# A change to a kernel

A Trainium2 kernel in Tile for eight cores. Each change is traced through the code before it is run; then its result is given, and at the end why.

## The reference

~~~python
import numpy as np
import jax
import jax.numpy as jnp
def _softmax(x, axis=-1):
    return jax.nn.softmax(x, axis=axis)
def _gelu(x):
    return jax.nn.gelu(x, approximate=True)
def _silu(x):
    return jax.nn.silu(x)
def _sigmoid(x):
    return jax.nn.sigmoid(x)
def _layernorm(x, axis=-1, eps=1e-05):
    m = jnp.mean(x, axis=axis, keepdims=True)
    v = jnp.var(x, axis=axis, keepdims=True)
    return (x - m) / jnp.sqrt(v + eps)
def _scatter_add(tgt, idx, src, axis=0):
    return tgt.at[idx].add(src)
def _segment_sum(src, seg, n):
    return jax.ops.segment_sum(src, seg, n)
kernel_name = 'mk_prb_d1_jaxref_r8_367c42'
def setup_float32(seed: int=0):
    np.random.seed(seed)
    _w = jnp.asarray
    def _L0_attn_setup():
        import jax, jax.numpy as jnp
        import numpy as np
        EMBED_DIM = 128
        NUM_HEADS = 16
        D_K = EMBED_DIM // NUM_HEADS
        B, T = (4, 256)
        key = jax.random.key(0)
        k_x, k_wqkv, k_wo = jax.random.split(key, 3)
        x = jax.random.normal(k_x, (B, T, EMBED_DIM), dtype=jnp.float32)
        std = np.sqrt(2.0 / EMBED_DIM).astype(np.float32)
        W_qkv = jax.random.normal(k_wqkv, (EMBED_DIM, 3 * EMBED_DIM), dtype=jnp.float32) * std
        b_qkv = jnp.zeros((3 * EMBED_DIM,), dtype=jnp.float32)
        W_o = jax.random.normal(k_wo, (EMBED_DIM, EMBED_DIM), dtype=jnp.float32) * std
        b_o = jnp.zeros((EMBED_DIM,), dtype=jnp.float32)
        return {'x': x, 'W_qkv': W_qkv, 'b_qkv': b_qkv, 'W_o': W_o, 'b_o': b_o}
    _L0_attn_in = _L0_attn_setup()
    def _L0_ffn_setup():
        import jax, jax.numpy as jnp
        import numpy as np
        B, S, D, F, E, K = (2, 256, 128, 256, 8, 2)
        key = jax.random.key(0)
        ks = jax.random.split(key, 5)
        scale = 0.02
        return {'x': jax.random.normal(ks[0], (B, S, D), dtype=jnp.float32), 'Wg': jax.random.normal(ks[1], (E, D), dtype=jnp.float32) * scale, 'W1': jax.random.normal(ks[2], (E, F, D), dtype=jnp.float32) * scale, 'W2': jax.random.normal(ks[3], (E, F, D), dtype=jnp.float32) * scale, 'W3': jax.random.normal(ks[4], (E, D, F), dtype=jnp.float32) * scale}
    _L0_ffn_in = _L0_ffn_setup()
    _d = {'L0_attn_x': _L0_attn_in['x'], 'L0_attn_W_qkv': _L0_attn_in['W_qkv'], 'L0_attn_b_qkv': _L0_attn_in['b_qkv'], 'L0_attn_W_o': _L0_attn_in['W_o'], 'L0_attn_b_o': _L0_attn_in['b_o'], 'L0_ffn_Wg': _L0_ffn_in['Wg'], 'L0_ffn_W1': _L0_ffn_in['W1'], 'L0_ffn_W2': _L0_ffn_in['W2'], 'L0_ffn_W3': _L0_ffn_in['W3']}
    _x0 = _d['L0_attn_x']
    _d['L0_attn_x'] = jax.random.normal(jax.random.fold_in(jax.random.key(0), 1), (4, 512, 128), dtype=_x0.dtype)
    del _x0
    return _d
def reference_float32(L0_attn_x, L0_attn_W_qkv, L0_attn_b_qkv, L0_attn_W_o, L0_attn_b_o, L0_ffn_Wg, L0_ffn_W1, L0_ffn_W2, L0_ffn_W3):
    def _L0_attn_ref(x, W_qkv, b_qkv, W_o, b_o):
        import jax, jax.numpy as jnp
        import numpy as np
        EMBED_DIM = 128
        NUM_HEADS = 16
        D_K = EMBED_DIM // NUM_HEADS
        B, T = (4, 256)
        Bsz, Tlen, D = x.shape
        qkv = x @ W_qkv + b_qkv
        q, k, v = jnp.split(qkv, 3, axis=-1)
        def heads(t):
            return t.reshape(Bsz, Tlen, NUM_HEADS, D_K).transpose(0, 2, 1, 3)
        q, k, v = (heads(q), heads(k), heads(v))
        scores = jnp.einsum('bhqd,bhkd->bhqk', q, k) / jnp.sqrt(jnp.float32(D_K))
        causal = jnp.tril(jnp.ones((Tlen, Tlen), dtype=bool))
        scores = jnp.where(causal[None, None], scores, -jnp.inf)
        attn = jax.nn.softmax(scores, axis=-1)
        out = jnp.einsum('bhqk,bhkd->bhqd', attn, v)
        out = out.transpose(0, 2, 1, 3).reshape(Bsz, Tlen, D)
        return out @ W_o + b_o
    def _L0_ffn_ref(x, Wg, W1, W2, W3):
        import jax, jax.numpy as jnp
        import numpy as np
        B, S, D, F, E, K = (2, 256, 128, 256, 8, 2)
        k = K
        scores = jnp.einsum('bsd,ed->bse', x, Wg)
        topk_scores, topk_idx = jax.lax.top_k(scores, k)
        topk_probs = jax.nn.softmax(topk_scores, axis=-1)
        h1 = jnp.einsum('bsd,efd->bsef', x, W1)
        h2 = jnp.einsum('bsd,efd->bsef', x, W2)
        hidden = jax.nn.silu(h1) * h2
        expert_out = jnp.einsum('bsef,edf->bsed', hidden, W3)
        onehot = jax.nn.one_hot(topk_idx, scores.shape[-1], dtype=x.dtype)
        gating = jnp.einsum('bsk,bske->bse', topk_probs, onehot)
        return jnp.einsum('bse,bsed->bsd', gating, expert_out)
    x = L0_attn_x
    xn = _layernorm(x, axis=-1)
    x = x + _L0_attn_ref(xn, L0_attn_W_qkv, L0_attn_b_qkv, L0_attn_W_o, L0_attn_b_o) + _L0_ffn_ref(xn, L0_ffn_Wg, L0_ffn_W1, L0_ffn_W2, L0_ffn_W3)
    return x
_drawn_inputs = setup_float32
def setup_float32(seed=0):
    import zlib
    import numpy as np
    out = dict(_drawn_inputs(seed))
    spreads = {'L0_attn_b_qkv': (0.0, 0.1), 'L0_attn_b_o': (0.0, 0.345)}
    factors = {'L0_ffn_Wg': 8.0, 'L0_ffn_W1': 8.0, 'L0_ffn_W2': 8.0, 'L0_ffn_W3': 8.0}
    for name, (base, spread) in spreads.items():
        noise = np.random.default_rng([zlib.crc32(name.encode()), seed]).standard_normal(out[name].shape)
        drawn = base * np.exp(spread * noise) if base else spread * noise
        out[name] = jnp.asarray(drawn.astype(out[name].dtype))
    for name, factor in factors.items():
        out[name] = (out[name] * factor).astype(out[name].dtype)
    return out
def setup_inputs():
    return {k: jnp.asarray(v).astype(jnp.bfloat16) for k, v in setup_float32(0).items()}
def reference(**inputs):
    out = reference_float32(**{k: v.astype(jnp.float32) for k, v in inputs.items()})
    return jax.tree.map(lambda v: v.astype(jnp.bfloat16), out)
~~~

## The kernel

This version passes the check below.

~~~python
import ml_dtypes
import numpy as np
import concourse.bass as bass
from concourse import mybir
from concourse.kernels.custom_comms.operand import get_peer_info
from concourse.libnrt import ArmIdentity, TRN2_NUM_CORES_PER_NODE
BF = mybir.dt.bfloat16
F32 = mybir.dt.float32
I32 = mybir.dt.int32
ACT = mybir.ActivationFunctionType
ALU = mybir.AluOpType
AX = mybir.AxisListType
ENG = mybir.EngineType
T, D, H, DK, E, F = 512, 128, 16, 8, 8, 256
NEG = -1.0e30
SCALE = float(DK) ** -0.5
SUM_LO, SUM_HI = 1.0e-18, 1.0e18
N_ARMS = 4 * TRN2_NUM_CORES_PER_NODE
def input_shard_spec():
    return {
        "L0_attn_x": (("core_a", "core_b"), None, None),
    }
def _chip(arm):
    first = int(arm) // 8 * 8
    cores = [ArmIdentity(k, n=N_ARMS) for k in range(first, first + 8)]
    return [c.pa for c in sorted(cores, key=lambda c: c.logical % 8)]
def _engines(src, dst):
    return get_peer_info(src, dst).peer_dma_mask.bit_count()
def _constants():
    iota = np.tile(np.arange(8, dtype=np.float32), (128, 1))
    hmx = np.zeros((128, 8, 64), np.float32)
    hmx[np.arange(128), (np.arange(128) // DK) % 8, :] = 1.0
    k = np.arange(128)[:, None, None]
    p = np.arange(2)[None, :, None]
    i = np.arange(64)[None, None, :]
    keep = (k <= 2 * i + p).astype(np.float32).reshape(128, 128)
    q = np.arange(128)[:, None, None]
    k = np.arange(256)[None, None, :]
    tri = np.where(k > 2 * q + p, NEG, 0.0).astype(np.float32)
    cb = np.concatenate([keep, iota], axis=1)
    return cb, hmx, tri
def kernel(tc, ins, outs):
    nc = tc.nc
    x = ins["L0_attn_x"]
    wqkv, bqkv = ins["L0_attn_W_qkv"], ins["L0_attn_b_qkv"]
    wo, bo = ins["L0_attn_W_o"], ins["L0_attn_b_o"]
    wg, w1, w2, w3 = ins["L0_ffn_Wg"], ins["L0_ffn_W1"], ins["L0_ffn_W2"], ins["L0_ffn_W3"]
    out = outs[0]
    cb_np, hmx_np, tri_np = _constants()
    cb_d = nc.inline_tensor(cb_np.astype(ml_dtypes.bfloat16), name="const_cb")
    hmx_d = nc.inline_tensor(hmx_np.astype(ml_dtypes.bfloat16), name="const_hm")
    tri_d = nc.inline_tensor(tri_np.astype(ml_dtypes.bfloat16), name="const_tri")
    with (
        tc.sbuf_pool(name="sb", bufs=1) as sb,
        tc.psum_pool(name="ps", bufs=2) as ps,
        tc.psum_pool(name="ms", bufs=3) as ms,
        tc.psum_pool(name="ps1", bufs=1) as ps1,
        nc.allow_low_precision(reason="bf16 operands"),
    ):
        order = tc.manual_schedule(engines={ENG.PE, ENG.DVE, ENG.Activation, ENG.Pool})
        order.__enter__()
        x_sb = sb.tile([128, 4, D], BF, name="x_sb")
        wqkv_sb = sb.tile([128, 384], BF, name="wqkv_sb")
        hmx = sb.tile([128, 8, 64], BF, name="hmx")
        cbt = sb.tile([128, 136], BF, name="cbt")
        xq = sb.tile([128, 2, 2, D], BF, name="xq")
        w1T = sb.tile([128, 1, E * F], BF, name="w1T")
        w2T = sb.tile([128, 1, E * F], BF, name="w2T")
        w3T = sb.tile([128, 2, E * D], BF, name="w3T")
        wo_sb = sb.tile([128, D], BF, name="wo_sb")
        bo_sb = sb.tile([1, D], BF, name="bo_sb")
        tri = sb.tile([128, 2, 256], BF, name="tri")
        nc.sync.dma_start(out=x_sb[:, 0:2], in_=x[0, 0:256].rearrange("(j p) d -> p j d", p=128))
        nc.scalar.preload_act_table_set("natural_log_exp_and_others")
        nc.scalar.dma_start(out=wqkv_sb[:], in_=wqkv[:, :])
        nc.sync.dma_start(out=x_sb[:, 2:4], in_=x[0, 256:512].rearrange("(j p) d -> p j d", p=128))
        nc.sync.dma_start(out=hmx[:], in_=hmx_d[:, :, :])
        nc.sync.dma_start(out=cbt[:], in_=cb_d[:, :])
        nc.sync.dma_start_transpose(out=w1T[:], in_=w1.rearrange("e f d -> (e f) d"))
        nc.sync.dma_start_transpose(out=w2T[:], in_=w2.rearrange("e f d -> (e f) d"))
        nc.sync.dma_start_transpose(out=w3T[:], in_=w3.rearrange("e d f -> (e d) f"))
        nc.sync.dma_start(out=tri[:], in_=tri_d[:, :, :])
        iota = cbt[:, 128:136]
        keep2 = cbt[:, 0:128].rearrange("k (p i) -> k p i", p=2)
        ident = sb.tile([128, 128], BF, name="ident")
        center = sb.tile([128, 128], BF, name="center")
        nc.vector.memset(ident[:], 0.0)
        nc.gpsimd.affine_select(
            out=ident[:], in_=ident[:], compare_op=ALU.not_equal, fill=1.0, base=0, pattern=[[-1, 128]],
            channel_multiplier=1,
        )
        zero = sb.tile([128, 512], BF, name="zero")
        nc.vector.memset(zero[:], 0.0)
        eps = sb.tile([128, 1], F32, name="eps")
        nc.vector.memset(eps[:], 1e-5)
        ones = sb.tile([128, 128], BF, name="ones")
        nc.vector.memset(ones[:], 1.0)
        pid = nc.vector.partition_id()
        par = nc.vector.snap(pid % 2, min_val=0, max_val=1)
        bqv = sb.tile([128, 2], BF, name="bqv")
        nc.gpsimd.dma_start(out=bqv[:], in_=bqkv.rearrange("(s p) -> p s", s=3)[:, 0::2])
        wg_sb = sb.tile([8, D], BF, name="wg_sb")
        nc.gpsimd.dma_start(out=wg_sb[:], in_=wg[:, :])
        nc.gpsimd.dma_start(
            out=xq[:].rearrange("q a c d -> q a (c d)"), in_=x[0].rearrange("(a q c) d -> q a (c d)", a=2, c=2)
        )
        nc.gpsimd.dma_start(out=wo_sb[:], in_=wo[:, :])
        nc.gpsimd.dma_start(out=bo_sb[:], in_=bo[:].rearrange("(o d) -> o d", o=1))
        P = sb.tile([128, 4, H, 4, 64], BF, name="P")
        vaug = sb.tile([128, 4, H, DK + 1], BF, name="vaug")
        recv = sb.tile([128, 4, 2, 2, D], BF, name="recv")
        bq = sb.tile([128, 1], F32, name="bq")
        bv = sb.tile([128, 128], BF, name="bv")
        KT = sb.tile([128, 512], BF, name="KT")
        selv = sb.tile([128, 64], BF, name="selv")
        nc.vector.tensor_copy(
            selv[:].unsqueeze(2), ident[:].rearrange("p (i c) -> p i c", c=2)[:, :, bass.ds(par, 1)]
        )
        nc.vector.tensor_scalar(center[:], ident[:], -1.0 / D, None, op0=ALU.add)
        nc.gpsimd.memset(vaug[:, :, :, DK : DK + 1], 1.0)
        nc.gpsimd.tensor_copy(bq[:], bqv[:, 0:1])
        nc.gpsimd.tensor_copy(bv[:], bqv[:, 1:2].to_broadcast([128, 128]))
        nc.gpsimd.memset(P[:, 1, :, 0, :], 0.0)
        bank = ps1.tile([128, 512], F32, name="bank")
        av = bank[:, 0:288].rearrange("p (a h d) -> p a h d", a=2, h=H)
        av0 = nc.tensor.matmul(
            bank[:], lhsT=zero[:, 0:128], rhs=zero[:], start=True, stop=False, skip_group_check=True,
        )
        def after(ins, first):
            tc.add_manual_dep(
                ins.ins, first.ins.name,
                mybir.DependencyInfo(mybir.DependencyClass.NoSync, mybir.DependencyReason.DATA),
                reason="psum group order",
            )
        def accumulate(dst, first, lhsT, rhs):
            m = nc.tensor.matmul(dst, lhsT=lhsT, rhs=rhs, start=False, stop=False, skip_group_check=True)
            after(m, first)
        def spin(n, w=224):
            for _ in range(n):
                accumulate(bank[:, 288 : 288 + w], av0, zero[:, 0:128], zero[:, 0:w])
        spin(7)
        st = sb.tile([128, 4, 6], F32, name="st")
        mv = sb.tile([128, 4, 2], F32, name="mv")
        lnv = sb.tile([128, 4], F32, name="lnv")
        rstd = sb.tile([128, 4], F32, name="rstd")
        rsb = sb.tile([128, 4], BF, name="rsb")
        def stats(a):
            for j in (2 * a, 2 * a + 1):
                nc.vector.bn_stats(st[:, j, :], x_sb[:, j, :])
            for j in (2 * a, 2 * a + 1):
                nc.vector.bn_aggr(mv[:, j, :], st[:, j, :])
        def inverse_std(a):
            two = slice(2 * a, 2 * a + 2)
            nc.scalar.activation(lnv[:, two], mv[:, two, 1], ACT.Ln, bias=eps[:])
            return two
        rT = sb.tile([128, 4, 128], BF, name="rT")
        xro = sb.tile([128, 2, 128], BF, name="xro")
        xoT = sb.tile([128, 2, 128], BF, name="xoT")
        rso = sb.tile([128, 2, 128], BF, name="rso")
        rsk = sb.tile([128, 4, 128], BF, name="rsk")
        wc = sb.tile([128, 384], BF, name="wc")
        wcq = ms.tile([128, 128], F32, name="wcq", tag="ms")
        rtp0 = ms.tile([128, 2, 128], BF, name="rtp0", tag="ms")
        rbp0 = ms.tile([128, 128], F32, name="rbp0", tag="ms")
        wck = ps.tile([128, 256], F32, name="wck", tag="sc")
        k0 = ps.tile([128, 256], F32, name="k0", tag="sc")
        def flip_x(a, dst):
            for f in range(2):
                nc.tensor.transpose(dst[:, f, :], x_sb[:, 2 * a + f, :], ident[:])
        def mine(dst, src):
            nc.vector.tensor_copy(
                dst.rearrange("p (f i) -> p f i", f=2).unsqueeze(3),
                src.rearrange("p f (i c) -> p f i c", c=2)[:, :, :, bass.ds(par, 1)],
            )
        qT = sb.tile([128, 256], BF, name="qT")
        QE = sb.tile([128, 8, 4, 64], BF, name="QE")
        def scale_q(a, q):
            dst = qT[:, 128 * a : 128 * a + 128]
            nc.vector.tensor_tensor(dst, q, rso[:, a, :], op=ALU.mult)
        def bias_q(a):
            dst = qT[:, 128 * a : 128 * a + 128]
            nc.vector.tensor_scalar(dst, dst, bq[:], SCALE, op0=ALU.add, op1=ALU.mult)
        def expand_q(t, eng=nc.vector):
            eng.tensor_tensor(
                QE[:, :, t, :], qT[:, 64 * t : 64 * t + 64].unsqueeze(1).to_broadcast([128, 8, 64]), hmx[:],
                op=ALU.mult,
            )
        keep = sb.tile([128, 64], BF, name="keep")
        def scores(j, t, between=None):
            scale = rstd[:, j : j + 1] if t < 2 else 1.0
            s = ps.tile([128, 2, 8, 64], F32, name="s", tag="sc")
            for r in range(2):
                rows = slice(64 * r, 64 * r + 64)
                nc.tensor.matmul(
                    s[:, r, :, :], lhsT=KT[rows, 128 * j : 128 * j + 128], rhs=QE[rows, :, t, :],
                    start=True, stop=True,
                )
            if between is not None:
                between()
            nc.scalar.activation(
                P[:, j, :, t, :], s[:].rearrange("p r h i -> p (r h) i"), ACT.Exp, scale=scale
            )
        def mask(j, eng=nc.vector):
            eng.tensor_tensor(
                P[:, j, :, j, :], P[:, j, :, j, :], keep[:].unsqueeze(1).to_broadcast([128, H, 64]), op=ALU.mult
            )
        def attend(a, j):
            for h in range(H):
                accumulate(
                    av[:, a, h, :], av0, P[:, j, h, 2 * a : 2 * a + 2, :].rearrange("p t i -> p (t i)"),
                    vaug[:, j, h, :],
                )
        rs = sb.tile([128, 2, H], F32, name="rs")
        rcp = sb.tile([128, 2, H], F32, name="rcp")
        at = sb.tile([128, 2, H, DK], BF, name="at")
        fine = sb.tile([128, 2, 2, H], F32, name="fine")
        good = sb.tile([128, 2, H], BF, name="good")
        def normalize():
            nc.vector.tensor_copy(rs[:], av[:, :, :, DK])
            nc.vector.reciprocal(rcp[:], rs[:])
            nc.vector.tensor_tensor(
                at[:], av[:, :, :, 0:DK], rcp[:].unsqueeze(3).to_broadcast([128, 2, H, DK]), op=ALU.mult
            )
        atT = sb.tile([128, 2, 128], BF, name="atT")
        xr = sb.tile([128, 2, D], F32, name="xr")
        def turn():
            atp = ms.tile([128, 2, 128], BF, name="atp", tag="ms")
            for a in range(2):
                nc.tensor.transpose(atp[:, a, :], at[:, a, :, :].rearrange("p h d -> p (h d)"), ident[:])
            nc.vector.tensor_copy(atT[:], atp[:])
        xoc = sb.tile([128, 2, D], F32, name="xoc")
        def residual():
            t = ms.tile([128, D], F32, name="cst", tag="ms")
            nc.tensor.matmul(t[:], lhsT=ones[0:1, :], rhs=bo_sb[:], start=True, stop=False)
            nc.tensor.matmul(t[:], lhsT=bv[:], rhs=wo_sb[:], start=False, stop=True)
            nc.vector.tensor_tensor(
                xoc[:].unsqueeze(2), t[:].unsqueeze(1).unsqueeze(1).to_broadcast([128, 2, 1, D]),
                xq[:, :, bass.ds(par, 1), :], op=ALU.add,
            )
        def project():
            yo = ms.tile([128, 2, D], F32, name="yo", tag="ms")
            for a in range(2):
                nc.tensor.matmul(yo[:, a, :], lhsT=atT[:, a, :], rhs=wo_sb[:], start=True, stop=True)
            nc.vector.tensor_tensor(xr[:], yo[:], xoc[:], op=ALU.add)
        wgT = sb.tile([128, 8], BF, name="wgT")
        wgc = sb.tile([128, 2, 8], BF, name="wgc")
        gate = sb.tile([128, 2, 8], BF, name="gate")
        rsn = sb.tile([128, 2], F32, name="rsn")
        m8 = sb.tile([128, 2, 8], F32, name="m8")
        i8 = sb.tile([128, 2, 8], mybir.dt.uint32, name="i8")
        i8f = sb.tile([128, 2, 2], F32, name="i8f")
        dm = sb.tile([128, 2], F32, name="dm")
        e2 = sb.tile([128, 2], F32, name="e2")
        pr = sb.tile([128, 2, 2], F32, name="pr")
        pick = sb.tile([128, 2, 2, 8], F32, name="pick")
        rslo = sb.tile([128, 4], BF, name="rslo")
        def gating_scores():
            gps = ms.tile([128, 3, 8], F32, name="gps", tag="ms")
            for a in range(2):
                for k in range(2):
                    nc.tensor.matmul(gps[:, a, :], lhsT=xro[:, a, :], rhs=wgc[:, k, :], start=k == 0, stop=k == 1)
                for f in range(2):
                    for k, part in enumerate((rsb, rslo)):
                        nc.tensor.matmul(
                            gps[64 * f : 64 * f + 64, 2, a : a + 1], lhsT=selv[:],
                            rhs=part[:, 2 * a + f : 2 * a + f + 1], start=k == 0, stop=k == 1,
                        )
            return gps
        def gating_steps(gps):
            for a in range(2):
                nc.vector.max(m8[:, a, :], gps[:, a, :])
            nc.vector.tensor_copy(rsn[:], gps[:, 2, 0:2])
            yield
            nc.vector.tensor_tensor(dm[:], m8[:, :, 1], m8[:, :, 0], op=ALU.subtract)
            for a in range(2):
                nc.vector.max_index(i8[:, a, :], m8[:, a, :], gps[:, a, :])
            yield
            nc.vector.tensor_tensor(dm[:], dm[:], rsn[:], op=ALU.mult)
            nc.vector.tensor_copy(i8f[:], i8[:, :, 0:2])
            yield
        def gating_exp():
            nc.scalar.activation(e2[:], dm[:], ACT.Exp)
        def weight_steps():
            nc.vector.tensor_scalar(pr[:, :, 0], e2[:], 1.0, None, op0=ALU.add)
            nc.vector.tensor_tensor(
                pick[:], iota.unsqueeze(1).unsqueeze(1).to_broadcast([128, 2, 2, 8]),
                i8f[:].unsqueeze(3).to_broadcast([128, 2, 2, 8]), op=ALU.is_equal,
            )
            yield
            nc.vector.reciprocal(pr[:, :, 0], pr[:, :, 0])
            yield
            nc.vector.tensor_tensor(pr[:, :, 1], pr[:, :, 0], e2[:], op=ALU.mult)
            yield
            nc.vector.tensor_tensor(pick[:], pick[:], pr[:].unsqueeze(3).to_broadcast([128, 2, 2, 8]), op=ALU.mult)
            yield
            nc.vector.tensor_tensor(gate[:], pick[:, :, 0, :], pick[:, :, 1, :], op=ALU.add)
        xe = sb.tile([128, E, 2, 128], BF, name="xe")
        def gate_x(half):
            gb = ms.tile([128, 4, 2, 128], BF, name="gb", tag="ms")
            for n in range(4):
                for a in range(2):
                    e = 4 * half + n
                    nc.tensor.transpose(gb[:, n, a, :], gate[:, a, e : e + 1].to_broadcast([128, 128]), ident[:])
            nc.vector.tensor_tensor(
                xe[:, 4 * half : 4 * half + 4, :, :], gb[:], xoT[:].unsqueeze(1).to_broadcast([128, 4, 2, 128]),
                op=ALU.mult,
            )
        def exp_std(dst, two):
            nc.scalar.activation(dst[:, two], lnv[:, two], ACT.Exp, scale=-0.5)
        stats(0)
        flip_x(0, rtp0)
        spin(1)
        nc.tensor.matmul(wcq[:], lhsT=center[:], rhs=wqkv_sb[:, 0:128], start=True, stop=True)
        nc.tensor.matmul(wck[:], lhsT=center[:], rhs=wqkv_sb[:, 128:384], start=True, stop=True)
        nc.scalar.copy(rT[:, 0:2, :], rtp0[:])
        two = inverse_std(0)
        exp_std(rsb, two)
        nc.scalar.copy(wc[:, 128:384], wck[:])
        exp_std(rstd, two)
        mine(xro[:, 0, :], rT[:, 0:2, :])
        nc.vector.tensor_copy(wc[:, 0:128], wcq[:])
        spin(1)
        rtp1 = ms.tile([128, 2, 128], BF, name="rtp1", tag="ms")
        flip_x(1, rtp1)
        for f in range(2):
            nc.tensor.matmul(
                rbp0[:, 64 * f : 64 * f + 64], lhsT=rsb[:, f : f + 1].to_broadcast([128, 128]), rhs=selv[:],
                start=True, stop=True,
            )
        for j in (2, 3):
            nc.vector.bn_stats(st[:, j, :], x_sb[:, j, :])
        nc.scalar.copy(rT[:, 2:4, :], rtp1[:])
        q0 = ms.tile([128, 128], F32, name="q0", tag="ms")
        nc.tensor.matmul(q0[:], lhsT=wc[:, 0:128], rhs=xro[:, 0, :], start=True, stop=True)
        nc.tensor.matmul(k0[:], lhsT=wc[:, 128:256], rhs=rT[:, 0:2, :], start=True, stop=True)
        nc.vector.tensor_copy(rso[:, 0, :], rbp0[:])
        for j in (2, 3):
            nc.vector.bn_aggr(mv[:, j, :], st[:, j, :])
        two = inverse_std(1)
        nc.scalar.copy(KT[:, 0:256], k0[:])
        exp_std(rsb, two)
        exp_std(rstd, two)
        nc.gpsimd.tensor_tensor(rslo[:], rstd[:], rsb[:], op=ALU.subtract)
        nc.gpsimd.memset(P[:, 3, :, 2, :], 0.0)
        k1 = ms.tile([128, 256], F32, name="k1", tag="ms")
        nc.tensor.matmul(k1[:], lhsT=wc[:, 128:256], rhs=rT[:, 2:4, :], start=True, stop=True)
        spin(4)
        scale_q(0, q0[:])
        mine(xro[:, 1, :], rT[:, 2:4, :])
        nc.vector.tensor_copy(keep[:].unsqueeze(1), keep2[:, bass.ds(par, 1), :])
        bias_q(0)
        def spread_keys(a):
            t = ms.tile([128, 2, 128], BF, name=f"rbp{a}", tag="ms")
            for f in range(2):
                j = 2 * a + f
                nc.tensor.transpose(t[:, f, :], rsb[:, j : j + 1].to_broadcast([128, 128]), ident[:])
            return t
        q1 = ms.tile([128, 144], F32, name="q1", tag="ms")
        rbp1 = spread_keys(1)
        nc.tensor.matmul(q1[:, 128:136], lhsT=wg_sb[:], rhs=ident[0:8, 0:8], start=True, stop=True)
        expand_q(0)
        nc.vector.tensor_copy(wgT[:], q1[:, 128:136])
        scores(0, 0)
        nc.tensor.matmul(q1[:, 136:144], lhsT=center[:], rhs=wgT[:], start=True, stop=True)
        nc.vector.tensor_copy(rsk[:, 2:4, :], rbp1[:])
        expand_q(1)
        nc.vector.tensor_copy(wgc[:, 0, :], q1[:, 136:144])
        mine(rso[:, 1, :], rsk[:, 2:4, :])
        nc.vector.tensor_tensor(wgc[:, 1, :], q1[:, 136:144], wgc[:, 0, :], op=ALU.subtract)
        spin(2)
        scores(0, 1)
        nc.tensor.matmul(q1[:, 0:128], lhsT=wc[:, 0:128], rhs=xro[:, 1, :], start=True, stop=True)
        nc.vector.tensor_tensor(KT[:, 256:512], k1[:], rsk[:, 2:4, :].rearrange("p f k -> p (f k)"), op=ALU.mult)
        scale_q(1, q1[:, 0:128])
        gps = gating_scores()
        steps = gating_steps(gps)
        bias_q(1)
        next(steps)
        next(steps)
        next(steps)
        scores(1, 1, gating_exp)
        expand_q(2)
        mask(0, nc.gpsimd)
        xc = ms.tile([128, 256], F32, name="xc", tag="ms")
        nc.tensor.matmul(xc[:], lhsT=center[:], rhs=xro[:].rearrange("p a i -> p (a i)"), start=True, stop=True)
        vps = ms.tile([128, 4, H, DK], F32, name="vps", tag="ms")
        for j in range(4):
            nc.tensor.matmul(vps[:, j, :, :], lhsT=rT[:, j, :], rhs=wc[:, 256:384], start=True, stop=True)
        spin(3)
        scores(2, 2)
        rbp2 = spread_keys(0)
        steps = weight_steps()
        next(steps)
        nc.vector.tensor_tensor(
            xoT[:].rearrange("p a i -> p (a i)"), xc[:], rso[:].rearrange("p a i -> p (a i)"), op=ALU.mult
        )
        next(steps)
        expand_q(3)
        next(steps)
        nc.vector.tensor_copy(rsk[:, 0:2, :], rbp2[:])
        next(steps)
        nc.vector.tensor_tensor(
            KT[:, 0:256], KT[:, 0:256], rsk[:, 0:2, :].rearrange("p f k -> p (f k)"), op=ALU.mult
        )
        for _ in steps:
            pass
        nc.vector.tensor_tensor(
            vaug[:, :, :, 0:DK], vps[:], rstd[:].unsqueeze(2).unsqueeze(3).to_broadcast([128, 4, H, DK]), op=ALU.mult
        )
        mask(1, nc.gpsimd)
        spin(3)
        scores(3, 3)
        gate_x(0)
        scores(0, 2)
        gate_x(1)
        mask(2, nc.gpsimd)
        mask(3, nc.gpsimd)
        nc.gpsimd.memset(recv[:], 0.0)
        def first(a, quad):
            h1 = ps.tile([128, 4, 2, 128], F32, name="h1", tag="sc")
            for n in range(4):
                for s in range(2):
                    nc.tensor.matmul(
                        h1[:, n, s, :], lhsT=w1T[:, 0, (8 * quad + 2 * n + s) * 128 : (8 * quad + 2 * n + s + 1) * 128], rhs=xoT[:, a, :], start=True, stop=True
                    )
            return h1
        def silu(h1, lo, hi):
            sl = sb.tile([128, hi - lo, 2, 128], BF, name="sl", bufs=6)
            nc.scalar.activation(sl[:], h1[:, lo:hi], ACT.Silu)
            return sl
        def second(a, pair, h2=None):
            if h2 is None:
                h2 = ms.tile([128, 2, 2, 128], F32, name="h2", tag="ms")[:]
            for n in range(2):
                for s in range(2):
                    e = 2 * pair + n
                    nc.tensor.matmul(
                        h2[:, n, s, :], lhsT=w2T[:, 0, (2 * e + s) * 128 : (2 * e + s + 1) * 128], rhs=xe[:, e, a, :], start=True, stop=True
                    )
            return h2
        def hidden(sl, h2, eng=nc.vector):
            hid = sb.tile([128, 2, 2, 128], BF, name="hid", bufs=8)
            eng.tensor_tensor(hid[:], sl, h2, op=ALU.mult)
            return hid
        def third(a, pair, hid):
            for n in range(2):
                for s in range(2):
                    accumulate(accs[a], starts[a], hid[:, n, s, :], w3T[:, s, (2 * pair + n) * D : (2 * pair + n + 1) * D])
        kept = {}
        def keep_second(a, pair):
            h2 = second(a, pair)
            kept[a, pair] = sb.tile([128, 2, 2, 128], BF, name=f"h2_{a}{pair}")
            nc.vector.tensor_copy(kept[a, pair][:], h2)
        sl, hid, h1 = {}, {}, {}
        def hide(a, pair, eng=nc.vector):
            hid[a, pair] = hidden(
                sl[a, pair // 2][:, 2 * (pair % 2) : 2 * (pair % 2) + 2], kept[a, pair][:], eng
            )
        scores(1, 2)
        attend(0, 0)
        residual()
        scores(0, 3)
        keep_second(0, 0)
        keep_second(0, 1)
        scores(1, 3)
        attend(0, 1)
        keep_second(0, 2)
        scores(2, 3)
        nc.scalar.preload_act_table_set("silu_and_others")
        keep_second(0, 3)
        attend(1, 0)
        h1[0, 0] = first(0, 0)
        sl[0, 0] = silu(h1[0, 0], 0, 4)
        attend(1, 1)
        h1[0, 1] = first(0, 1)
        sl[0, 1] = silu(h1[0, 1], 0, 4)
        keep_second(1, 0)
        attend(1, 3)
        attend(1, 2)
        keep_second(1, 1)
        normalize()
        h1[1, 0] = first(1, 0)
        sl[1, 0] = silu(h1[1, 0], 0, 4)
        hide(0, 0)
        hide(0, 1, nc.gpsimd)
        nc.gpsimd.tensor_scalar(fine[:, 0], rs[:], SUM_LO, None, op0=ALU.is_ge)
        nc.gpsimd.tensor_scalar(fine[:, 1], rs[:], SUM_HI, None, op0=ALU.is_le)
        nc.gpsimd.tensor_tensor(good[:], fine[:, 0], fine[:, 1], op=ALU.mult)
        cnt = sb.tile([1, 1], I32, name="cnt")
        cntf = sb.tile([1, 1], F32, name="cntf")
        accs = [bank[:, 0:128], None]
        starts = [
            nc.tensor.matmul(
                accs[0], lhsT=zero[:, 0:128], rhs=zero[:, 0:128], start=True, stop=False, skip_group_check=True
            ),
            None,
        ]
        third(0, 0, hid[0, 0])
        turn()
        h1[1, 1] = first(1, 1)
        hide(0, 2)
        hide(0, 3, nc.gpsimd)
        project()
        third(0, 1, hid[0, 1])
        sla = silu(h1[1, 1], 0, 2)
        slb = silu(h1[1, 1], 2, 4)
        h2l = ps.tile([128, 2, 2, 2, 128], F32, name="h2l", tag="sc")
        for pair in (2, 3):
            second(1, pair, h2l[:, pair - 2])
        hide(1, 0)
        hide(1, 1, nc.gpsimd)
        cps = ms.tile([1, 32], F32, name="cps", tag="ms")
        nc.tensor.matmul(cps[:], lhsT=ones[:, 0:1], rhs=good[:].rearrange("p a h -> p (a h)"), start=True, stop=True)
        third(0, 2, hid[0, 2])
        third(0, 3, hid[0, 3])
        accs[1] = ms.tile([128, D], F32, name="acc", tag="ms")[:]
        starts[1] = nc.tensor.matmul(
            accs[1], lhsT=zero[:, 0:128], rhs=zero[:, 0:128], start=True, stop=False, skip_group_check=True
        )
        third(1, 0, hid[1, 0])
        hid[1, 2] = hidden(sla[:], h2l[:, 0])
        third(1, 2, hid[1, 2])
        third(1, 1, hid[1, 1])
        nc.vector.tensor_reduce(cntf[:], cps[:], axis=AX.X, op=ALU.add)
        hid[1, 3] = hidden(slb[:], h2l[:, 1])
        nc.vector.tensor_copy(cnt[:], cntf[:])
        third(1, 3, hid[1, 3])
        order.__exit__(None, None, None)
        count = nc.values_load(
            cnt[0:1, 0:1], min_val=0, max_val=4096,
        )
        with tc.If(count < 2 * H * 128):
            with tc.For_i(0, 8, 1) as hh:
                qs = sb.tile([128, 256], BF, name="qs")
                nc.vector.tensor_copy(
                    qs[:].unsqueeze(1), QE[:, bass.ds(hh, 1), :, :].rearrange("p h t i -> p h (t i)")
                )
                for g in range(2):
                    rows = slice(64 * g, 64 * g + 64)
                    for a in range(2):
                        n = 2 * a + 2
                        sf = ps.tile([128, 2, 256], F32, name="sf", tag="sc")
                        nc.tensor.matmul(
                            sf[:, 0 : a + 1].rearrange("q a k -> q (a k)"),
                            lhsT=qs[rows, 128 * a : 128 * a + 128],
                            rhs=KT[rows, 0 : 256 * (a + 1)], start=True, stop=True,
                        )
                        sm = sb.tile([128, 2, 256], F32, name="sm", tag="sm")
                        if a:
                            nc.vector.tensor_copy(sm[:, 0, :], sf[:, 0, :])
                        nc.vector.tensor_tensor(
                            sm[:, a, :].unsqueeze(1), sf[:, a, :].unsqueeze(1),
                            tri[:, bass.ds(par, 1), :], op=ALU.add,
                        )
                        mx = sb.tile([128, 1], F32, name="mx", tag="mx")
                        nc.vector.tensor_reduce(
                            mx[:], sm[:, 0 : a + 1, :].rearrange("q a k -> q (a k)"), axis=AX.X, op=ALU.max
                        )
                        nc.vector.tensor_scalar(mx[:], mx[:], -1.0, None, op0=ALU.mult)
                        pf = sb.tile([128, 512], BF, name="pf", tag="pf")
                        nc.scalar.activation(
                            pf[:, 0 : 256 * (a + 1)],
                            sm[:, 0 : a + 1, :].rearrange("q a k -> q (a k)"), ACT.Exp, bias=mx[:],
                        )
                        pt = ps.tile([128, 4, 128], BF, name="pt", tag="sc")
                        for j in range(n):
                            nc.tensor.transpose(pt[:, j, :], pf[:, 128 * j : 128 * j + 128], ident[:])
                        pts = sb.tile([128, 4, 128], BF, name="pts", tag="pts")
                        nc.vector.tensor_copy(pts[:, 0:n, :], pt[:, 0:n, :])
                        avf = ps.tile([128, DK + 1], F32, name="avf", tag="sc")
                        for j in range(n):
                            nc.tensor.matmul(
                                avf[:], lhsT=pts[:, j, :],
                                rhs=vaug[:, j, bass.ds(hh + 8 * g, 1), :].rearrange("p h d -> p (h d)"),
                                start=j == 0, stop=j == n - 1,
                            )
                        rf = sb.tile([128, 1], F32, name="rf", tag="rf")
                        nc.vector.reciprocal(rf[:], avf[:, DK : DK + 1])
                        nc.vector.tensor_scalar(
                            at[:, a, bass.ds(hh + 8 * g, 1), :].rearrange("p h d -> p (h d)"), avf[:, 0:DK], rf[:],
                            None, op0=ALU.mult,
                        )
            turn()
            project()
        o = sb.tile([128, 2, D], BF, name="o")
        for a in range(2):
            nc.vector.tensor_tensor(o[:, a, :], accs[a], xr[:, a, :], op=ALU.add)
        with tc.collective(
            replica_groups=[list(range(8))], shared_outs=[recv[:]], sems=1
        ) as cc:
            (arrived,) = cc.sems
            for arm in tc.SwitchCoreId([ENG.Pool], n=N_ARMS):
                rank = arm.logical % 8
                cores = _chip(arm)
                if rank:
                    peer = get_peer_info(arm.pa, cores[0])
                    for a in range(2):
                        cc.remote_dma(
                            recv[:, rank // 2, a, rank % 2, :], o[:, a, :], remote_sem=arrived,
                            pid=peer.peer_pid, routing_id=peer.peer_routing_id,
                            dma_engine_mask=peer.peer_dma_mask,
                        )
                else:
                    cc.wait_entry_barrier(synchronizes=[recv[:]])
                    cc.wait_inc(arrived, 2 * sum(_engines(c, arm.pa) for c in cores[1:]), acquire=[recv[:]])
        ov = out.rearrange("b (a q p) d -> q b a p d", a=2, p=2)
        nc.sync.dma_start(out=ov[:, 0, :, 0, :], in_=o[:])
        nc.scalar.dma_start(out=ov[:, 0, :, 1, :], in_=recv[:, 0, :, 1, :])
        nc.sync.dma_start(
            out=ov[:, 1:4].rearrange("q b a p d -> q (b a) (p d)"),
            in_=recv[:, 1:4].rearrange("q b a p d -> q (b a) (p d)"),
        )
~~~

## The check

Each version is built for the chip and then run in the instruction-level simulator with its race detector on. The run must end, and the outputs must be finite and agree with the reference within bounds. A version can fail by a data race, a semaphore race, a deadlock, NaN or inf, wrong values, a read of memory that it has not written, or a refusal by the build. The simulator fills memory that was never written with NaN and refuses most reads of bytes that still belong to an earlier tile. Tile gives a tile its slot at its first write; tiles of one tag take their slots in the order in which the code first writes them, while other ready work may be reordered; a deadlock over slots is found when the kernel is built. The race detector takes semaphore waits and drains, with what follows from them, as order. Queue order serves between TensorE's matmuls and transposes, except in the row-tile case below; on another engine it does not order a compute instruction's write after an earlier compute instruction's read, whatever the distance. It also counts as data races, when nothing orders them, two engines on one PSUM bank and 32-partition quadrant, reads included; two matmuls from different row tiles of one tiling mode into one bank and quadrant; and two Pool instructions in which different Q7 cores both read or both write the same 16 partitions, the cores being counted from each operand's start partition. A wait on an engine's compute instruction covers its earlier compute instructions. Most reads of SBUF or PSUM bytes last written under another tensor's name are refused, padding included.

## Change 1, to the kernel above

~~~diff
--- before.py
+++ after.py
@@ -233,6 +233,7 @@
             t = ms.tile([128, D], F32, name="cst", tag="ms")
             nc.tensor.matmul(t[:], lhsT=ones[0:1, :], rhs=bo_sb[:], start=True, stop=False)
             nc.tensor.matmul(t[:], lhsT=bv[:], rhs=wo_sb[:], start=False, stop=True)
+            yield
             nc.vector.tensor_tensor(
                 xoc[:].unsqueeze(2), t[:].unsqueeze(1).unsqueeze(1).to_broadcast([128, 2, 1, D]),
                 xq[:, :, bass.ds(par, 1), :], op=ALU.add,
@@ -389,6 +390,8 @@
         spin(3)
         scores(2, 2)
         rbp2 = spread_keys(0)
+        rest = residual()
+        next(rest)
         steps = weight_steps()
         next(steps)
         nc.vector.tensor_tensor(
@@ -408,10 +411,13 @@
             vaug[:, :, :, 0:DK], vps[:], rstd[:].unsqueeze(2).unsqueeze(3).to_broadcast([128, 4, H, DK]), op=ALU.mult
         )
         mask(1, nc.gpsimd)
-        spin(3)
+        for _ in rest:
+            pass
         scores(3, 3)
+        spin(2)
+        scores(0, 2)
         gate_x(0)
-        scores(0, 2)
+        scores(1, 2)
         gate_x(1)
         mask(2, nc.gpsimd)
         mask(3, nc.gpsimd)
@@ -456,74 +462,66 @@
             hid[a, pair] = hidden(
                 sl[a, pair // 2][:, 2 * (pair % 2) : 2 * (pair % 2) + 2], kept[a, pair][:], eng
             )
-        scores(1, 2)
+        accs = [bank[:, 384:512], bank[:, 0:128]]
+        starts = [av0, None]
+        scores(0, 3)
         attend(0, 0)
-        residual()
-        scores(0, 3)
+        scores(1, 3)
         keep_second(0, 0)
         keep_second(0, 1)
-        scores(1, 3)
-        attend(0, 1)
-        keep_second(0, 2)
         scores(2, 3)
         nc.scalar.preload_act_table_set("silu_and_others")
-        keep_second(0, 3)
-        attend(1, 0)
+        keep_second(0, 2)
         h1[0, 0] = first(0, 0)
         sl[0, 0] = silu(h1[0, 0], 0, 4)
-        attend(1, 1)
+        attend(0, 1)
         h1[0, 1] = first(0, 1)
         sl[0, 1] = silu(h1[0, 1], 0, 4)
-        keep_second(1, 0)
+        attend(1, 0)
+        attend(1, 1)
+        keep_second(0, 3)
         attend(1, 3)
         attend(1, 2)
-        keep_second(1, 1)
+        hide(0, 0)
+        hide(0, 1, nc.gpsimd)
         normalize()
+        keep_second(1, 0)
         h1[1, 0] = first(1, 0)
         sl[1, 0] = silu(h1[1, 0], 0, 4)
-        hide(0, 0)
-        hide(0, 1, nc.gpsimd)
+        third(0, 0, hid[0, 0])
+        turn()
+        h1[1, 1] = first(1, 1)
+        sla = silu(h1[1, 1], 0, 2)
+        slb = silu(h1[1, 1], 2, 4)
         nc.gpsimd.tensor_scalar(fine[:, 0], rs[:], SUM_LO, None, op0=ALU.is_ge)
         nc.gpsimd.tensor_scalar(fine[:, 1], rs[:], SUM_HI, None, op0=ALU.is_le)
         nc.gpsimd.tensor_tensor(good[:], fine[:, 0], fine[:, 1], op=ALU.mult)
         cnt = sb.tile([1, 1], I32, name="cnt")
         cntf = sb.tile([1, 1], F32, name="cntf")
-        accs = [bank[:, 0:128], None]
-        starts = [
-            nc.tensor.matmul(
-                accs[0], lhsT=zero[:, 0:128], rhs=zero[:, 0:128], start=True, stop=False, skip_group_check=True
-            ),
-            None,
-        ]
-        third(0, 0, hid[0, 0])
-        turn()
-        h1[1, 1] = first(1, 1)
+        third(0, 1, hid[0, 1])
         hide(0, 2)
+        project()
         hide(0, 3, nc.gpsimd)
-        project()
-        third(0, 1, hid[0, 1])
-        sla = silu(h1[1, 1], 0, 2)
-        slb = silu(h1[1, 1], 2, 4)
+        keep_second(1, 1)
+        third(0, 2, hid[0, 2])
+        hide(1, 0)
+        hide(1, 1, nc.gpsimd)
+        starts[1] = nc.tensor.matmul(
+            accs[1], lhsT=zero[:, 0:128], rhs=zero[:, 0:128], start=True, stop=False, skip_group_check=True
+        )
+        cps = ms.tile([1, 32], F32, name="cps", tag="ms")
+        nc.tensor.matmul(cps[:], lhsT=ones[:, 0:1], rhs=good[:].rearrange("p a h -> p (a h)"), start=True, stop=True)
         h2l = ps.tile([128, 2, 2, 2, 128], F32, name="h2l", tag="sc")
         for pair in (2, 3):
             second(1, pair, h2l[:, pair - 2])
-        hide(1, 0)
-        hide(1, 1, nc.gpsimd)
-        cps = ms.tile([1, 32], F32, name="cps", tag="ms")
-        nc.tensor.matmul(cps[:], lhsT=ones[:, 0:1], rhs=good[:].rearrange("p a h -> p (a h)"), start=True, stop=True)
-        third(0, 2, hid[0, 2])
         third(0, 3, hid[0, 3])
-        accs[1] = ms.tile([128, D], F32, name="acc", tag="ms")[:]
-        starts[1] = nc.tensor.matmul(
-            accs[1], lhsT=zero[:, 0:128], rhs=zero[:, 0:128], start=True, stop=False, skip_group_check=True
-        )
         third(1, 0, hid[1, 0])
         hid[1, 2] = hidden(sla[:], h2l[:, 0])
+        nc.vector.tensor_reduce(cntf[:], cps[:], axis=AX.X, op=ALU.add)
+        nc.vector.tensor_copy(cnt[:], cntf[:])
+        hid[1, 3] = hidden(slb[:], h2l[:, 1])
+        third(1, 1, hid[1, 1])
         third(1, 2, hid[1, 2])
-        third(1, 1, hid[1, 1])
-        nc.vector.tensor_reduce(cntf[:], cps[:], axis=AX.X, op=ALU.add)
-        hid[1, 3] = hidden(slb[:], h2l[:, 1])
-        nc.vector.tensor_copy(cnt[:], cntf[:])
         third(1, 3, hid[1, 3])
         order.__exit__(None, None, None)
         count = nc.values_load(
~~~

### Trace

1. Diff, in order.
 - `residual()` gains a `yield` between its two matmuls into `cst` (tag "ms") and its DVE add into `xoc`.
 - After `spread_keys(0)`, `rest = residual(); next(rest)` issues those matmuls early. The add runs after `mask(1, nc.gpsimd)`, in place of `spin(3)`.
 - `spin(2)` is added after `scores(3, 3)`. `scores(0, 2)` moves before `gate_x(0)`, and `scores(1, 2)` before `gate_x(1)`.
 - `accs` becomes `[bank[:, 384:512], bank[:, 0:128]]` and `starts` becomes `[av0, None]`. Both accumulators are now in the single bank of `ps1`.
 - The late phase is reordered: `attend`, `keep_second`, `first`, `hide`, `normalize`, `turn`, `project`, `third`.
 - The zeroing matmul on `bank[:, 0:128]` that was `starts[0]` is removed. `starts[1]` becomes a `start=True` matmul on `bank[:, 0:128]`, placed after `third(0, 2)`. The "acc" tile of tag "ms" is gone.
 - The `cps`, `h2l`, `cntf` and `cnt` lines move.

2. Early residual: are its operands written, and does it get a slot? `bv`, `wo_sb`, `bo_sb`, `ones` and `xq` are all written earlier, under those names. Tag "ms" has 3 slots. The sequence here is `xc`, `vps`, `rbp2`, `cst`, so `cst` takes the slot of `xc`. That slot is released by the DVE write of `xoT`. In DVE order the only thing just before it is `next(steps)`, which needs `e2` from `gating_exp`, emitted in `scores(1, 1, ...)`. No later TensorE work is needed, so PE waits and then proceeds.

3. Following "ms" tiles: `gb` of `gate_x(0)` takes the slot of `rbp2`, freed by the copy to `rsk[:, 0:2, :]`. `gb` of `gate_x(1)` takes that of `vps`, freed by the `vaug` product. The first `h2` takes that of `cst`, freed by `for _ in rest`, which DVE issues before the gate products. No cycle of slots appears. `residual` has no other caller, and its second half is exhausted, so `xoc` is complete before `project()`.

4. Scores: is every pair still present, with its operands ready? Calls are (0,0), (0,1), (1,1), (2,2), (3,3), (0,2), (1,2), (0,3), (1,3), (2,3): ten, as before. The scaling of `KT[:, 0:256]` and `expand_q(2)`, `expand_q(3)` precede the first t = 2 use with `j` below 2. The zeroed blocks of `P` and the masks are unchanged. Each `s` is 4 KiB per partition, two banks, and its two row tiles write one bank each, so no two row tiles share a bank.

5. Attends: (0,0), (0,1), (1,0), (1,1), (1,3), (1,2) all precede `normalize()`. They accumulate into columns 0:288 with `start=False` after `av0`. The `spin` calls put zeros into 288:512, which includes the new 384:512, but all of them come before the first `third`. So `accs[0]` holds 0 with its bits set when `third(0, 0)` begins. Its reliance on `av0` as the opener holds up to that point.

6. Is there a bank conflict between `third(0, 0)` on PE and `normalize()` on DVE, both in `bank`? They are accesses to one tile, so dependencies within that bank order PE after the DVE reads of `av`. The DVE reads need the attends and `hide(0, 0)`, which needs only `sl[0, 0]` and `kept[0, 0]`. No PE instruction after `third(0, 0)` is among the needs, so no deadlock here. Likewise `starts[1]` overwrites 0:128 after `normalize()` has read it.

7. Late tiles: `h1[0,0]`, `h1[0,1]`, `h1[1,0]`, `h1[1,1]`, `h2l` go through two "sc" slots, each released by a silu that needs no later PE work. Five `sl` tiles fit `bufs=6`, and eight `hid` tiles fit `bufs=8`. Each `hide` follows its `keep_second`: (0,0) to (0,3), (1,0), (1,1). `good` is written before `cps`, and `cps` is read before `cnt`. These orders close.

8. Does `starts[1]` disturb `accs[0]`? The line is
 `starts[1] = nc.tensor.matmul(accs[1], ..., start=True, stop=False, skip_group_check=True)`
with `accs[1] = bank[:, 0:128]`, on 128 output partitions. The Trainium skill's page on PSUM states that a `first_mm` matmul clears the `has_written` bits of the whole 2 KiB bank on the quadrants it writes, not just its own columns. `bank` is 512 fp32, 2048 bytes, exactly one bank, and M = 128 covers all four quadrants. So the bits of columns 384:512 are cleared while their data stays, and only columns 0:128 have their bits set again.

9. Is group 0 finished by then? The PE order written is: `third(0, 0)`, `third(0, 1)`, `third(0, 2)`, then `starts[1]`, `cps`, the `second` calls into `h2l`, then `third(0, 3, hid[0, 3])`. PE is in `manual_schedule`, so this order is kept, and matmuls run in program order. So group 0 is still open when its bits are cleared.

10. By hand on `third(0, 3)`, four matmuls into 384:512 with `start=False`:
 - n = 0, s = 0: bits clear, so it overwrites the twelve products of pairs 0, 1 and 2 and sets the bits.
 - n = 0, s = 1: bits set, adds.
 - n = 1, s = 0 and s = 1: add.
 The bank ends with experts 6 and 7 only; experts 0 to 5 are lost for a = 0. The same Trainium skill page says such a clear gives wrong numbers and no error. `skip_group_check=True` is set on these matmuls.

11. Does group 1 suffer? `third(1, 0)`, `(1, 1)`, `(1, 2)` and `(1, 3)` all follow `starts[1]`, and no `start=True` on `bank` comes after it. `cps` is in another bank. Group 1 is right.

12. Size of the error: `o[:, 0, :]` is `accs[0]` plus `xr[:, 0, :]`. The FFN weights are multiplied by 8, so expert outputs are not small beside the residual. With top-2 of 8 gating, most tokens lose one or both chosen experts. This affects half of the rows each core produces, and the values stay finite.

13. Weighing: slots, orders and first writes close in steps 2 to 7. The single fault found is the lost partial sum of step 10, certain on every schedule since PE order is fixed. The forecast is finite output with wrong values in the a = 0 half.

Verdict before the run: it gives wrong values (chance of passing: 3 in 100).

### Result

The version gave wrong values.

~~~text
AssertionError: relative error 5.886023e-01 > 2e-2
assert 0.5886022787735202 < 0.02
~~~

## Trying a fix

Steps 8 to 10 found this fault: `starts[1]` clears the bits of columns 384:512 before `third(0, 3)`, which then overwrites pairs 0 to 2. The lost expert sums explain the relative error 5.886023e-01 against 2e-2. The opener can follow `third(0, 3)` and precede `third(1, 0)`.

~~~diff
--- before.py
+++ after.py
@@ -507,7 +507,4 @@
         hide(1, 0)
         hide(1, 1, nc.gpsimd)
-        starts[1] = nc.tensor.matmul(
-            accs[1], lhsT=zero[:, 0:128], rhs=zero[:, 0:128], start=True, stop=False, skip_group_check=True
-        )
         cps = ms.tile([1, 32], F32, name="cps", tag="ms")
         nc.tensor.matmul(cps[:], lhsT=ones[:, 0:1], rhs=good[:].rearrange("p a h -> p (a h)"), start=True, stop=True)
@@ -516,4 +513,7 @@
             second(1, pair, h2l[:, pair - 2])
         third(0, 3, hid[0, 3])
+        starts[1] = nc.tensor.matmul(
+            accs[1], lhsT=zero[:, 0:128], rhs=zero[:, 0:128], start=True, stop=False, skip_group_check=True
+        )
         third(1, 0, hid[1, 0])
         hid[1, 2] = hidden(sla[:], h2l[:, 0])
~~~

All sixteen `third` matmuls of group 0 now precede the clear, which leaves their data readable; group 1 still opens before its first product. No matmul on `bank` follows with `start=True`. Nothing between the old and new places needs `starts[1]`, so no new wait closes a cycle, and no tile is added. The remaining risk is a second fault, such as a race, hidden behind the wrong values. Chance of passing: 92 in 100.

The patched version passed the check.

The run confirms that opening group 1 after `third(0, 3)` closes the fault; the patched version was not run on a chip. The patch cures it: `third(1, 0)` already stood behind `third(0, 3)`, so only the opener loses its earlier place. Both accumulators stay in `bank`, as the change intended. A separate tile of tag "ms" for `accs[1]`, as before the change, would be another place to mend.

## Why change 1 failed

The deciding rule comes from the Trainium skill's PSUM page: `first_mm` clears the bits, not the data, of the whole 2 KiB bank on every quadrant written, so disjoint columns do not protect an open sum. Before the change the second accumulator had a tile of its own, and `bank[:, 0:128]` was reopened only after `normalize()`, with no other open sum there. By the page's measurements a trn2 chip would lose the sum too.

The trace in hindsight. The forecast of the trace was right. Steps 8 to 10 decide it and hold. Step 7 overstates one point on which nothing turns: a silu releases each `h1` tile, but the two DVE products of `hidden` release `h2l`. The patched version keeps the early residual, the new score order and both accumulators in `bank`, so in the simulator its pass settles the doubts of steps 2 to 6, the reopening of `bank[:, 0:128]` after `normalize()` included. The size of the error in step 12 was argued, not computed.

To carry over. When a change moves a second accumulator into a PSUM bank that already holds one, list every `start=True` matmul on that bank and check that, when it is issued, no other group on the 32-partition quadrants it writes holds a partial sum with products still to come. Disjoint columns do not protect such a group; disjoint quadrants do.
